# A change to a kernel

A Trainium2 kernel in Tile for eight cores. Each change is traced through the code before it is run; then its result is given, and at the end why.

## The inputs

From the reference program:

~~~python
kernel_name = 'mk_decoder_postln_d1_seqx_r8_79860c'
~~~

The reference program's inputs, by name, type and shape, before any split over the cores:

~~~text
x: bfloat16 [16, 56, 512]
ctx_4096: bfloat16 [16, 1500, 512]
L0_attn_norm_w: bfloat16 [512]
L0_attn_in_proj_w: bfloat16 [18560, 512]
L0_attn_conv_w: bfloat16 [10240, 4]
L0_attn_conv_b: bfloat16 [10240]
L0_attn_dt_bias: bfloat16 [128]
L0_attn_A_log: bfloat16 [128]
L0_attn_Dp: bfloat16 [128]
L0_attn_gnorm_w: bfloat16 [8192]
L0_attn_out_proj_w: bfloat16 [512, 8192]
L0_ffn_W_base: bfloat16 [512, 512]
L0_ffn_b_base: bfloat16 [512]
L0_ffn_W_router: bfloat16 [8, 512]
L0_ffn_lora_A: bfloat16 [8, 16, 512]
L0_ffn_lora_B: bfloat16 [8, 512, 16]
~~~

## The kernel

This version passes the check below. Lines that stand in the diff are not repeated here, as marked.

~~~python
# ... lines 1 to 5 stand in the diff
ET = mybir.EngineType
bf = mybir.dt.bfloat16
f32 = mybir.dt.float32
GROUPS = [list(range(8))]
EPS = 1e-5
LNEXP = "natural_log_exp_and_others"
def input_shard_spec():
    return {}
def kernel(tc, ins, outs):
    nc = tc.nc
    V, A, G, T, SY = nc.vector, nc.scalar, nc.gpsimd, nc.tensor, nc.sync
    ins = {k: v[tuple(slice(None) for _ in v.shape)] for k, v in ins.items()}
    x = ins["x"]
    ctx = ins["ctx_4096"]
    W = ins["L0_attn_in_proj_w"]
    out = outs[0]
    with (
        tc.tile_pool(name="const", bufs=1) as cp,
        tc.tile_pool(name="work", bufs=2) as wp,
        tc.tile_pool(name="psum", bufs=8, space=bass.MemoryType.PSUM) as pp,
        tc.manual_schedule(engines={ET.PE, ET.Activation, ET.DVE, ET.Pool, ET.SP}),
# ... lines 27 to 45 stand in the diff
        for q in range(1, 4):
            Wh.append(loadT(f"Wh{q}", pid * 1024 + 8192 + 256 * q, 256))
            Wg.append(loadT(f"Wg{q}", pid * 1024 + 256 * q, 256))
        WoT = cp.tile([128, 8, 512], bf, name="WoT")
# ... lines 50 to 56 stand in the diff
        LB = cp.tile([128, 512], bf, name="LB")
        for h in range(2):
            src = ctx[bass.ds(pid + 8 * h, 1)].rearrange("o s d -> (o s) d")
            SY.dma_start_transpose(out=KT[h][:, :, 0:1488], in_=src[0:1488, :])
# ... lines 61 to 89 stand in the diff
        G.dma_start(out=cb[:, 0:8], in_=cbd[bass.ds(pidg * 1024, 1024)].rearrange("(k p) -> p k", p=128))
        dpt = cp.tile([128, 8], bf, name="dpt")
        dps = ins["L0_attn_Dp"][bass.ds(pidg * 16, 16)].rearrange("(k two) -> two k", two=2)
        for i in range(2):
# ... lines 94 to 115 stand in the diff
        bb = cp.tile([1, 512], bf, name="bb")
        def mk_diag(eng, j):
            eng.tensor_tensor(
                out=diag[j][:],
                in0=ident[:].unsqueeze(1).to_broadcast([128, 4, 128]),
                in1=cw[:, j, :].unsqueeze(2).to_broadcast([128, 4, 128]),
# ... lines 122 to 154 stand in the diff
            A.activation(out=az[:], in_=az[:], func=AF.Ln, bias=1.0)
            V.scalar_tensor_tensor(out=dt[h][:], in0=z[:], scalar=0.0, in1=az[:], op0=OP.max, op1=OP.add)
# ... lines 157 to 175 stand in the diff
            if kind == "B":
                return WB, 0, 8
# ... lines 178 to 197 stand in the diff
        def s_conv(it):
# ... lines 199 to 214 stand in the diff
            h, k = it
            hid = st[it]["hid"]
# ... lines 217 to 223 stand in the diff
                in1=dt[h][:, :, 2 * k : 2 * k + 2].unsqueeze(3).to_broadcast([112, 4, 2, 64]),
# ... lines 225 to 264 stand in the diff
            lnt = wp.tile([128, 448], f32, name="ln", bufs=1)
            A.activation(out=lnt[:], in_=pss[h][:], func=AF.Ln, scale=1.0 / 1024, bias=epsc[:])
# ... lines 267 to 275 stand in the diff
                in0=po[:].rearrange("p (s t) -> p s t", s=8),
                in1=rs[:].rearrange("p (s t) -> p s t", s=8),
                op=OP.mult,
            )
        def a2a(h):
            tile_mesh_alltoall_device(
                tc,
                recvs[h][:].rearrange("p r o t -> p r (o t)"),
# ... lines 284 to 293 stand in the diff
            V.bn_stats(out=s6[lo : lo + n], in_=src)
            mv = wp.tile([128, 2], f32, name="bmv")
            V.bn_aggr(out=mv[lo : lo + n], in_=s6[lo : lo + n])
            r = wp.tile([128, 1], f32, name="brs")
            A.activation(out=r[lo : lo + n], in_=mv[lo : lo + n, 1:2], func=AF.Ln, bias=epsc[lo : lo + n])
            A.activation(out=r[lo : lo + n], in_=r[lo : lo + n], func=AF.Exp, scale=-0.5)
            return mv, r
        def norm(dst, src, mv, r, n, lo=0):
# ... lines 302 to 371 stand in the diff
            V.reciprocal(out=rS[:], in_=tot[:])
            z2 = wp.tile([128, 512], f32, name="z2", bufs=1)
            V.scalar_tensor_tensor(out=z2[:], in0=Z[:], scalar=rS[:], in1=x1[:], op0=OP.mult, op1=OP.add)
# ... lines 375 to 391 stand in the diff
            V.max(out=m8[:], in_=H[:, 128:136])
            n1 = wp.tile([128, 1], f32, name="n1")
            V.tensor_scalar(out=n1[:], in0=m8[:, 0:1], scalar1=-1.0, scalar2=None, op0=OP.mult)
            e = wp.tile([128, 8], f32, name="e")
            A.activation(out=e[:], in_=H[:, 128:136], func=AF.Exp, bias=n1[:])
            we = wp.tile([128, 8], f32, name="we")
            den = wp.tile([128, 1], f32, name="den")
            V.scalar_tensor_tensor(out=we[:], in0=H[:, 128:136], scalar=m8[:, 1:2], in1=e[:], op0=OP.is_ge, op1=OP.mult, accum_out=den[:])
            V.reciprocal(out=den[:], in_=den[:])
            V.tensor_scalar(out=we[:], in0=we[:], scalar1=den[:], scalar2=2.0, op0=OP.mult, op1=OP.mult)
            hw = wp.tile([128, 8, 16], bf, name="hw")
            V.tensor_tensor(out=hw[:], in0=H[:, 0:128].rearrange("p (e r) -> p e r", e=8), in1=we[:].unsqueeze(2).to_broadcast([128, 8, 16]), op=OP.mult)
            pw = ps([128, 128], bf)
            T.transpose(pw[:], hw[:].rearrange("p e r -> p (e r)"), ident[:])
            hwT = wp.tile([128, 128], bf, name="hwT")
            V.tensor_copy(out=hwT[:], in_=pw[:])
            T.matmul(F[:], lhsT=hwT[:], rhs=LB[:], start=False, stop=True)
# ... lines 409 to 430 stand in the diff
        def load_ffn():
            G.dma_start(out=wr[:], in_=ins["L0_ffn_W_router"][:, :])
            for oc in range(4):
                G.dma_start(out=lbn[:, oc], in_=ins["L0_ffn_lora_B"][:, oc * 128 : oc * 128 + 128, :].rearrange("e p r -> p e r"))
            G.dma_start(out=bb[:], in_=ins["L0_ffn_b_base"].unsqueeze(0))
        def ffn_weights():
            p = ps([128, 4, 8], bf)
            for d in range(4):
                T.transpose(p[:, d, :], wr[:, d * 128 : d * 128 + 128], ident[0:8, 0:8])
            V.tensor_copy(out=RA[:, :, 128:136], in_=p[:])
            p = ps([128, 512], bf)
            for oc in range(4):
# ... lines 443 to 542 stand in the diff
~~~

## The check

Each version is built for the chip and then run in the instruction-level simulator with its race detector on. The run must end, and the outputs must be finite and agree with the reference within bounds. A version can fail by a data race, a semaphore race, a deadlock, NaN or inf, wrong values, a read of memory that it has not written, or a refusal by the build. The simulator fills memory that was never written with NaN and refuses most reads of bytes that still belong to an earlier tile. Tile gives a tile its slot at its first write; tiles of one tag take their slots in the order in which the code first writes them, while other ready work may be reordered; a deadlock over slots is found when the kernel is built.

## Change 1, to the kernel above

~~~diff
--- before.py
+++ after.py
@@ -1,5 +1,5 @@
 from concourse import bass, mybir
-from concourse.kernels.custom_comms.mesh import tile_mesh_allgather_device, tile_mesh_alltoall_device
+from concourse.kernels.custom_comms.mesh import tile_mesh_alltoall_device
 AF = mybir.ActivationFunctionType
 OP = mybir.AluOpType
 AX = mybir.AxisListType
@@ -27,19 +27,41 @@
     ):
         def ps(shape, dt=f32, name="ps"):
             return pp.tile(shape, dt, name=name, tag="ps")
+        ones = cp.tile([128, 512], bf, name="ones")
+        V.memset(ones[:], 1.0)
+        ident = cp.tile([128, 128], bf, name="ident")
+        G.memset(ident[:], 0.0)
+        U = cp.tile([112, 112], bf, name="U")
+        V.memset(U[:], 1.0)
+        mCB = cp.tile([112, 112], bf, name="mCB")
+        V.memset(mCB[:], 1.0)
+        epsc = cp.tile([128, 1], f32, name="epsc")
+        V.memset(epsc[:], EPS)
+        one1 = cp.tile([1, 1], f32, name="one1")
+        V.memset(one1[:], 1.0)
+        nX = 6
+        Xs = [cp.tile([128, 8, 60], bf, name=f"X{i}") for i in range(nX)]
+        for t in Xs:
+            V.memset(t[:, :, 0:4], 0.0)
+        junk = ps([128, 512])
+        for _ in range(11):
+            T.matmul(junk[:], lhsT=ones[:, 0:128], rhs=ones[:], start=True, stop=True)
+        nw = cp.tile([128, 4], bf, name="nw")
+        A.dma_start(out=nw[:], in_=ins["L0_attn_norm_w"].rearrange("(k p) -> p k", p=128))
         xT = [cp.tile([128, 4, 448], bf, name=f"xT{h}") for h in range(2)]
-        hT = [cp.tile([128, 4, 448], bf, name=f"hT{h}") for h in range(2)]
+        xn = cp.tile([128, 4, 448], bf, name="xn")
         def load_xT(h):
             SY.dma_start_transpose(out=xT[h][:], in_=x[8 * h : 8 * h + 8].rearrange("b s d -> (b s) d"))
         load_xT(0)
+        pida = nc.scalar.partition_id()
         pid = nc.sync.partition_id()
-        def loadT(name, row0, n):
+        def loadT(name, row0, n, eng=SY):
             t = cp.tile([128, 4, n], bf, name=name)
-            SY.dma_start_transpose(out=t[:], in_=W[bass.ds(row0, n), :])
+            eng.dma_start_transpose(out=t[:], in_=W[bass.ds(row0, n), :])
             return t
-        WB = loadT("WB", pid * 128 + 16384, 128)
+        WB = loadT("WB", pida * 128 + 16384, 128, A)
+        WC = loadT("WC", pida * 128 + 17408, 128, A)
         Wdt = loadT("Wdt", pid * 16 + 18432, 16)
-        WC = loadT("WC", pid * 128 + 17408, 128)
         Wh = [loadT("Wh0", pid * 1024 + 8192, 256)]
         load_xT(1)
         Wg = [loadT("Wg0", pid * 1024, 256)]
@@ -50,7 +72,10 @@
         SY.dma_start_transpose(out=WoT[:], in_=ins["L0_attn_out_proj_w"][:, bass.ds(pid * 1024, 1024)])
         KT = [cp.tile([128, 4, 1504], bf, name=f"KT{h}") for h in range(2)]
         KTt = [cp.tile([128, 4, 16], bf, name=f"KTt{h}") for h in range(2)]
-        VV = [cp.tile([128, 2, 6, 512], bf, name=f"VV{h}") for h in range(2)]
+        Mraw = cp.tile([128, 4 * 1792], bf, name="Mraw")
+        M = [Mraw[0:112, q * 1792 : (q + 1) * 1792].rearrange("p (a i) -> p a i", a=16) for q in range(4)]
+        VV0 = cp.tile([128, 2, 6, 512], bf, name="VV0")
+        VV = [VV0[:], Mraw[:, 0:6144].rearrange("p (g c d) -> p g c d", g=2, c=6)]
         xo = cp.tile([128, 512], bf, name="xo")
         RA = cp.tile([128, 4, 144], bf, name="RA")
         WbT = cp.tile([128, 4, 512], bf, name="WbT")
@@ -61,29 +86,21 @@
             SY.dma_start_transpose(out=KTt[h][:], in_=src[1484:1500, :])
         SY.dma_start_transpose(out=RA[:, :, 0:128], in_=ins["L0_ffn_lora_A"].rearrange("e r d -> (e r) d"))
         SY.dma_start_transpose(out=WbT[:], in_=ins["L0_ffn_W_base"][:, :])
-        nw = cp.tile([128, 4], bf, name="nw")
-        A.dma_start(out=nw[:], in_=ins["L0_attn_norm_w"].rearrange("(k p) -> p k", p=128))
-        ident = cp.tile([128, 128], bf, name="ident")
-        G.memset(ident[:], 0.0)
         G.affine_select(out=ident[:], in_=ident[:], pattern=[[-1, 128]], compare_op=OP.not_equal, fill=1.0, base=0, channel_multiplier=1)
+        G.affine_select(out=mCB[:], in_=mCB[:], pattern=[[1, 112]], compare_op=OP.is_ge, fill=0.0, base=0, channel_multiplier=-1)
+        G.affine_select(out=mCB[:, 56:112], in_=mCB[:, 56:112], pattern=[[0, 56]], compare_op=OP.is_ge, fill=0.0, base=-56, channel_multiplier=1)
+        G.affine_select(out=U[:], in_=U[:], pattern=[[-1, 112]], compare_op=OP.is_gt, fill=0.0, base=0, channel_multiplier=1)
+        G.affine_select(out=U[:, 0:56], in_=U[:, 0:56], pattern=[[0, 56]], compare_op=OP.is_ge, fill=0.0, base=55, channel_multiplier=-1)
         pidg = nc.gpsimd.partition_id()
         cw = cp.tile([128, 10, 4], bf, name="cw")
         cb = cp.tile([128, 10], bf, name="cb")
         cwd, cbd = ins["L0_attn_conv_w"], ins["L0_attn_conv_b"]
+        for j, base in ((8, 8192), (9, 9216)):
+            G.dma_start(out=cw[:, j, :], in_=cwd[bass.ds(pidg * 128 + base, 128), :])
         alog = cp.tile([112, 16], bf, name="alog")
         G.dma_start(out=alog[:], in_=ins["L0_attn_A_log"][bass.ds(pidg * 16, 16)].unsqueeze(0).to_broadcast([112, 16]))
         dtb = cp.tile([112, 16], bf, name="dtb")
         G.dma_start(out=dtb[:], in_=ins["L0_attn_dt_bias"][bass.ds(pidg * 16, 16)].unsqueeze(0).to_broadcast([112, 16]))
-        U = cp.tile([112, 112], bf, name="U")
-        V.memset(U[:], 1.0)
-        G.affine_select(out=U[:], in_=U[:], pattern=[[-1, 112]], compare_op=OP.is_gt, fill=0.0, base=0, channel_multiplier=1)
-        G.affine_select(out=U[:, 0:56], in_=U[:, 0:56], pattern=[[0, 56]], compare_op=OP.is_ge, fill=0.0, base=55, channel_multiplier=-1)
-        mCB = cp.tile([112, 112], bf, name="mCB")
-        V.memset(mCB[:], 1.0)
-        G.affine_select(out=mCB[:], in_=mCB[:], pattern=[[1, 112]], compare_op=OP.is_ge, fill=0.0, base=0, channel_multiplier=-1)
-        G.affine_select(out=mCB[:, 56:112], in_=mCB[:, 56:112], pattern=[[0, 56]], compare_op=OP.is_ge, fill=0.0, base=-56, channel_multiplier=1)
-        for j, base in ((8, 8192), (9, 9216)):
-            G.dma_start(out=cw[:, j, :], in_=cwd[bass.ds(pidg * 128 + base, 128), :])
         G.dma_start(out=cw[:, 0:8, :], in_=cwd[bass.ds(pidg * 1024, 1024), :].rearrange("(k p) f -> p k f", p=128))
         for j, base in ((8, 8192), (9, 9216)):
             G.dma_start(out=cb[:, j : j + 1], in_=cbd[bass.ds(pidg * 128 + base, 128)].unsqueeze(1))
@@ -94,22 +111,15 @@
             G.dma_start(out=dpt[64 * i : 64 * i + 64, :], in_=dps[i : i + 1, :].to_broadcast([64, 8]))
         gw = cp.tile([128, 8], bf, name="gw")
         G.dma_start(out=gw[:], in_=ins["L0_attn_gnorm_w"][bass.ds(pidg * 1024, 1024)].rearrange("(k p) -> p k", p=128))
-        ones = cp.tile([128, 128], bf, name="ones")
-        V.memset(ones[:], 1.0)
-        epsc = cp.tile([128, 1], f32, name="epsc")
-        V.memset(epsc[:], EPS)
-        nX = 4
-        Xs = [cp.tile([128, 8, 60], bf, name=f"X{i}") for i in range(nX)]
-        for t in Xs:
-            V.memset(t[:, :, 0:4], 0.0)
         nwf = cp.tile([128, 4], f32, name="nwf")
-        cwf = None
+        cwf = cp.tile([128, 10, 4], f32, name="cwf")
         cbf = cp.tile([128, 10], f32, name="cbf")
         gwf = cp.tile([128, 8], f32, name="gwf")
         dpf = cp.tile([128, 8], f32, name="dpf")
         triX = cp.tile([112, 56, 16], bf, name="triX")
         diag = [cp.tile([128, 4, 128], bf, name=f"diag{j}") for j in range(10)]
         Aneg = cp.tile([112, 16], f32, name="Aneg")
+        ident2 = cp.tile([128, 128], bf, name="ident2")
         SI = cp.tile([128, 64], bf, name="SI")
         SIf = cp.tile([128, 64], f32, name="SIf")
         SW = cp.tile([128, 128], f32, name="SW")
@@ -122,33 +132,34 @@
                 op=OP.mult,
             )
         dt = [cp.tile([112, 4, 16], f32, name=f"dt{h}") for h in range(2)]
-        rsb = [cp.tile([128, 448], f32, name="rsb")] * 2
-        M = [[cp.tile([112, 16, 112], bf, name=f"M{h}_{q}") for q in range(4)] for h in range(1)] * 2
-        L = [cp.tile([112, 4, 16, 56], bf, name="L")] * 2
+        rsb = cp.tile([128, 448], f32, name="rsb")
+        L = cp.tile([112, 4, 16, 56], bf, name="L")
         send = cp.tile([128, 8, 4, 56], bf, name="send")
         recvs = [cp.tile([128, 8, 4, 56], bf, name=f"recv{h}") for h in range(2)]
-        def prep_a(h, eng):
+        hT = xT
+        def rms_sq(h):
             s2 = wp.tile([128, 4, 448], bf, name="s2", bufs=1)
-            if eng is V:
-                V.tensor_tensor(out=s2[:], in0=xT[h][:], in1=xT[h][:], op=OP.mult)
-            else:
-                A.activation(out=s2[:], in_=xT[h][:], func=AF.Square)
+            return s2
+        def rms_scale(s2):
             p = ps([128, 448])
-            for d in range(4):
-                T.matmul(p[:], lhsT=ones[:], rhs=s2[:, d, :], start=d == 0, stop=d == 3)
+            for d in (2, 3, 0, 1):
+                T.matmul(p[:], lhsT=ones[:, 0:128], rhs=s2[:, d, :], start=d == 2, stop=d == 1)
             lnt = wp.tile([128, 448], f32, name="ln", bufs=1)
             A.activation(out=lnt[:], in_=p[:], func=AF.Ln, scale=1.0 / 512, bias=epsc[:])
-            A.activation(out=rsb[h][:], in_=lnt[:], func=AF.Exp, scale=-0.5)
-        def prep_b(h):
-            for d in range(4):
-                V.scalar_tensor_tensor(out=hT[h][:, d, :], in0=xT[h][:, d, :], scalar=nwf[:, d : d + 1], in1=rsb[h][:], op0=OP.mult, op1=OP.mult)
-        def dts(h):
+            A.activation(out=rsb[:], in_=lnt[:], func=AF.Exp, scale=-0.5)
+        def dt_mm(src):
             p = ps([112, 4, 16])
             for q in range(4):
                 for d in range(4):
-                    T.matmul(p[:, q, :], lhsT=hT[h][:, d, q * 112 : q * 112 + 112], rhs=Wdt[:, d, :], start=d == 0, stop=d == 3)
+                    T.matmul(p[:, q, :], lhsT=src[:, d, q * 112 : q * 112 + 112], rhs=Wdt[:, d, :], start=d == 0, stop=d == 3)
+            return p
+        def dts(h, p, rst=None):
             z = wp.tile([112, 4, 16], f32, name="z")
-            V.tensor_tensor(out=z[:], in0=p[:], in1=dtb[:].unsqueeze(1).to_broadcast([112, 4, 16]), op=OP.add)
+            if rst is not None:
+                V.tensor_tensor(out=z[:], in0=p[:], in1=rst[:].unsqueeze(2).to_broadcast([112, 4, 16]), op=OP.mult)
+                V.tensor_tensor(out=z[:], in0=z[:], in1=dtb[:].unsqueeze(1).to_broadcast([112, 4, 16]), op=OP.add)
+            else:
+                V.tensor_tensor(out=z[:], in0=p[:], in1=dtb[:].unsqueeze(1).to_broadcast([112, 4, 16]), op=OP.add)
             az = wp.tile([112, 4, 16], f32, name="az")
             V.scalar_tensor_tensor(out=az[:], in0=z[:], scalar=-1.0, in1=z[:], op0=OP.mult, op1=OP.max)
             A.activation(out=az[:], in_=az[:], func=AF.Exp, scale=-1.0)
@@ -157,19 +168,20 @@
             aa = wp.tile([112, 4, 16], bf, name="aa")
             V.tensor_tensor(out=aa[:], in0=dt[h][:], in1=Aneg[:].unsqueeze(1).to_broadcast([112, 4, 16]), op=OP.mult)
             return aa
-        def segs(h, aa):
-            for q in range(4):
-                am = wp.tile([112, 56, 16], bf, name="am")
-                V.tensor_tensor(
-                    out=am[:],
-                    in0=aa[:, q, :].unsqueeze(1).to_broadcast([112, 56, 16]),
-                    in1=triX[:],
-                    op=OP.mult,
-                )
-                for e in range(2):
-                    p = ps([112, 8, 56])
-                    T.matmul(p[:], lhsT=U[:], rhs=am[:].rearrange("p i a -> p a i")[:, e * 8 : e * 8 + 8, :], start=True, stop=True)
-                    A.activation(out=L[h][:, q, e * 8 : e * 8 + 8, :], in_=p[:], func=AF.Exp)
+        def seg(q, aa, eng):
+            am = wp.tile([112, 56, 16], bf, name="am")
+            eng.tensor_tensor(
+                out=am[:],
+                in0=aa[:, q, :].unsqueeze(1).to_broadcast([112, 56, 16]),
+                in1=triX[:],
+                op=OP.mult,
+            )
+            return am
+        def seg_exp(q, am):
+            for e in range(2):
+                p = ps([112, 8, 56])
+                T.matmul(p[:], lhsT=U[:], rhs=am[:].rearrange("p i a -> p a i")[:, e * 8 : e * 8 + 8, :], start=True, stop=True)
+                A.activation(out=L[:, q, e * 8 : e * 8 + 8, :], in_=p[:], func=AF.Exp)
         st = {}
         xctr = [0]
         def wsel(kind):
@@ -178,20 +190,20 @@
             if kind == "C":
                 return WC, 0, 9
             return Wh[kind // 2], (kind % 2) * 128, kind
-        def proj(h, w, c0):
+        def proj(src, w, c0):
             p = ps([128, 448])
             for d in range(4):
-                T.matmul(p[:], lhsT=w[:, d, c0 : c0 + 128], rhs=hT[h][:, d, :], start=d == 0, stop=d == 3)
+                T.matmul(p[:], lhsT=w[:, d, c0 : c0 + 128], rhs=src[:, d, :], start=d == 0, stop=d == 3)
             return p
-        def s_proj(it):
+        def s_proj(it, raw=False):
             h, kind = it
             w, c0, j = wsel(kind)
-            p = proj(h, w, c0)
+            p = proj(xn if raw else hT[h], w, c0)
             X = Xs[xctr[0] % nX]
             xctr[0] += 1
             src = p[:].rearrange("p (b t) -> p b t", b=8)
-            if kind in ("B", "C") or xctr[0] % 2:
-                V.tensor_copy(out=X[:, :, 4:60], in_=src)
+            if raw:
+                V.tensor_tensor(out=X[:, :, 4:60], in0=src, in1=rsb[:].rearrange("p (b t) -> p b t", b=8), op=OP.mult)
             else:
                 A.copy(out=X[:, :, 4:60], in_=src)
             st[it] = {"X": X}
@@ -199,16 +211,28 @@
             h, kind = it
             _, _, j = wsel(kind)
             X = st[it]["X"]
-            pc = ps([128, 448])
-            for i in range(4):
-                T.matmul(pc[:].rearrange("p (b t) -> p b t", b=8), lhsT=diag[j][:, i, :], rhs=X[:, :, 1 + i : 57 + i], start=i == 0, stop=i == 3)
-            hid = wp.tile([128, 448], bf, name="hid", bufs=4)
-            A.activation(out=hid[:], in_=pc[:], func=AF.Silu, bias=cbf[:, j : j + 1])
+            if it in DVE_CONV:
+                acc = wp.tile([128, 8, 56], f32, name="acc")
+                V.tensor_scalar(out=acc[:], in0=X[:, :, 1:57], scalar1=cwf[:, j, 0:1], scalar2=None, op0=OP.mult)
+                for i in range(1, 4):
+                    V.scalar_tensor_tensor(out=acc[:], in0=X[:, :, 1 + i : 57 + i], scalar=cwf[:, j, i : i + 1], in1=acc[:], op0=OP.mult, op1=OP.add)
+                src = acc[:].rearrange("p b t -> p (b t)")
+            else:
+                pc = ps([128, 448])
+                for i in range(4):
+                    T.matmul(pc[:].rearrange("p (b t) -> p b t", b=8), lhsT=diag[j][:, i, :], rhs=X[:, :, 1 + i : 57 + i], start=i == 0, stop=i == 3)
+                src = pc[:]
+            st[it]["pc"] = src
+        def s_silu(it):
+            h, kind = it
+            j = wsel(kind)[2]
+            hid = wp.tile([128, 448], bf, name="hid", bufs=7)
+            A.activation(out=hid[:], in_=st[it].pop("pc"), func=AF.Silu, bias=cbf[:, j : j + 1])
             st[it]["hid"] = hid
         def s_gate(it):
             h, k = it
-            pg = proj(h, Wg[k // 2], (k % 2) * 128)
-            sg = wp.tile([128, 448], bf, name="sg", bufs=4)
+            pg = proj(hT[h], Wg[k // 2], (k % 2) * 128)
+            sg = wp.tile([128, 448], bf, name="sg", bufs=6)
             A.activation(out=sg[:], in_=pg[:], func=AF.Silu)
             st[it]["sg"] = sg
         def s_tr(it):
@@ -217,7 +241,7 @@
             pt = ps([112, 4, 128], bf)
             for q in range(4):
                 T.transpose(pt[:, q, :], hid[:, q * 112 : q * 112 + 112], ident[:])
-            hd = wp.tile([112, 4, 2, 64], bf, name="hd", bufs=3)
+            hd = wp.tile([112, 4, 2, 64], bf, name="hd", bufs=5)
             V.tensor_tensor(
                 out=hd[:],
                 in0=pt[:].rearrange("p q (a b) -> p q a b", a=2),
@@ -225,40 +249,40 @@
                 op=OP.mult,
             )
             st[it]["hd"] = hd
-        def s_Y(it):
+        def s_Y(it, sq_eng=None):
             h, k = it
             s = st[it]
             py = ps([128, 448])
             for q in range(4):
                 for e in range(2):
-                    T.matmul(py[64 * e : 64 * e + 64, q * 112 : q * 112 + 112], lhsT=s["hd"][:, q, e, :], rhs=M[h][q][:, 2 * k + e, :], start=True, stop=True)
+                    T.matmul(py[64 * e : 64 * e + 64, q * 112 : q * 112 + 112], lhsT=s["hd"][:, q, e, :], rhs=M[q][:, 2 * k + e, :], start=True, stop=True)
             y1 = wp.tile([128, 448], bf, name="y1")
             V.scalar_tensor_tensor(out=y1[:], in0=s["hid"][:], scalar=dpf[:, k : k + 1], in1=py[:], op0=OP.mult, op1=OP.add)
             yy = wp.tile([128, 448], bf, name="yy", bufs=11)
             V.tensor_tensor(out=yy[:], in0=y1[:], in1=s["sg"][:], op=OP.mult)
             sq = wp.tile([128, 448], bf, name="sq", bufs=3)
-            G.tensor_tensor(out=sq[:], in0=yy[:], in1=yy[:], op=OP.mult)
+            (sq_eng or G).tensor_tensor(out=sq[:], in0=yy[:], in1=yy[:], op=OP.mult)
             s["yy"], s["sq"] = yy, sq
         pss = {}
         def s_ss(it):
             h, k = it
             if k == 0:
                 pss[h] = ps([128, 448])
-            T.matmul(pss[h][:], lhsT=ones[:], rhs=st[it]["sq"][:], start=k == 0, stop=k == 7)
-        def cbM(h, eng):
+            T.matmul(pss[h][:], lhsT=ones[:, 0:128], rhs=st[it]["sq"][:], start=k == 0, stop=k == 7)
+        def cbM(h):
             Bt, Ct = st[(h, "B")]["hid"], st[(h, "C")]["hid"]
+            p = ps([112, 4, 112])
+            cbm = wp.tile([112, 4, 112], bf, name="cbm", bufs=1)
             for q in range(4):
-                p = ps([112, 112])
-                T.matmul(p[:], lhsT=Bt[:, q * 112 : q * 112 + 112], rhs=Ct[:, q * 112 : q * 112 + 112], start=True, stop=True)
-                cbm = wp.tile([112, 112], bf, name="cbm", bufs=4)
-                V.tensor_tensor(out=cbm[:], in0=p[:], in1=mCB[:], op=OP.mult)
-                st[(h, "cbm", q)] = cbm
+                T.matmul(p[:, q, :], lhsT=Bt[:, q * 112 : q * 112 + 112], rhs=Ct[:, q * 112 : q * 112 + 112], start=True, stop=True)
+            V.tensor_tensor(out=cbm[:], in0=p[:], in1=mCB[:].unsqueeze(1).to_broadcast([112, 4, 112]), op=OP.mult)
+            st[(h, "cbm")] = cbm
         def mkM(h, q, eng):
-            cbm = st[(h, "cbm", q)]
+            cbm = st[(h, "cbm")]
             eng.tensor_tensor(
-                out=M[h][q][:].rearrange("p a (b i) -> p a b i", b=2),
-                in0=L[h][:, q].unsqueeze(2).to_broadcast([112, 16, 2, 56]),
-                in1=cbm[:].rearrange("p (b i) -> p b i", b=2).unsqueeze(1).to_broadcast([112, 16, 2, 56]),
+                out=M[q].rearrange("p a (b i) -> p a b i", b=2),
+                in0=L[:, q].unsqueeze(2).to_broadcast([112, 16, 2, 56]),
+                in1=cbm[:, q].rearrange("p (b i) -> p b i", b=2).unsqueeze(1).to_broadcast([112, 16, 2, 56]),
                 op=OP.mult,
             )
         def gnorm(h):
@@ -267,9 +291,9 @@
             rs = wp.tile([128, 448], f32, name="rsg", bufs=1)
             A.activation(out=rs[:], in_=lnt[:], func=AF.Exp, scale=-0.5)
             return rs
-        def outp(h, po, oc, ks, first, last):
+        def outp(h, po, oc, ks):
             for k in ks:
-                T.matmul(po[:], lhsT=WoT[:, k, oc * 128 : oc * 128 + 128], rhs=st[(h, k)]["yy"][:], start=first and k == ks[0], stop=last and k == ks[-1])
+                T.matmul(po[:], lhsT=WoT[:, k, oc * 128 : oc * 128 + 128], rhs=st[(h, k)]["yy"][:], start=k == 0, stop=k == 7)
         def evac_out(h, po, oc, rs):
             V.tensor_tensor(
                 out=send[:, :, oc, :],
@@ -284,10 +308,11 @@
                 send[:].rearrange("p r o t -> p r (o t)"),
                 replica_groups=GROUPS,
             )
-        q2 = cp.tile([128, 512], bf, name="q2")
         x2b = cp.tile([128, 512], bf, name="x2b")
         x1 = cp.tile([128, 512], f32, name="x1")
         Pt = [cp.tile([128, 768], bf, name=f"P{h}") for h in range(2)]
+        qTs = [cp.tile([128, 4, 64], bf, name=f"qT{h}") for h in range(2)]
+        qlo = [cp.tile([128, 4, 64], bf, name=f"qlo{h}") for h in range(2)]
         jt = {}
         def ln_stats(src, n, lo=0):
             s6 = wp.tile([128, 6], f32, name="bst")
@@ -302,70 +327,90 @@
             V.tensor_scalar(out=dst, in0=src, scalar1=mv[lo : lo + n, 0:1], scalar2=r[lo : lo + n], op0=OP.subtract, op1=OP.mult)
         def at_ln(h):
             r, lo = recvs[h], 64 * h
-            idh = ident[lo : lo + 56, lo : lo + 56]
-            z = ps([128, 512])
-            zz = z[lo : lo + 56, :]
-            T.matmul(zz, lhsT=idh, rhs=xo[lo : lo + 56, :], start=True, stop=False)
-            for R in range(8):
-                for oc in range(4):
-                    T.matmul(z[lo : lo + 56, oc * 128 : oc * 128 + 128], lhsT=r[:, R, oc, :], rhs=ident[:], start=False, stop=False, skip_group_check=True)
-            T.matmul(zz, lhsT=idh, rhs=xo[lo : lo + 56, :], start=False, stop=True)
-            mv, rr = ln_stats(zz, 56, lo)
-            norm(q2[lo : lo + 56, :], zz, mv, rr, 56, lo)
-            norm(x1[lo : lo + 56, :], zz, mv, rr, 56, lo)
+            z = ps([128, 4, 56])
+            T.matmul(z[:], lhsT=ident[:], rhs=r[:, 0], start=True, stop=False)
+            for d in range(4):
+                T.matmul(z[:, d, :], lhsT=xo[lo : lo + 56, d * 128 : d * 128 + 128], rhs=ident2[lo : lo + 56, lo : lo + 56], start=False, stop=False, skip_group_check=True)
+            for R in range(1, 8):
+                T.matmul(z[:], lhsT=ident[:], rhs=r[:, R], start=False, stop=R == 7)
+            zq = wp.tile([128, 4, 2, 56], bf, name="zq")
+            V.tensor_copy(out=zq[:, :, 0, :], in_=z[:])
+            A.activation(out=zq[:, :, 1, :], in_=z[:], func=AF.Square)
+            p = ps([128, 2, 56])
+            for d in range(4):
+                T.matmul(p[:], lhsT=ones[:, 0:128], rhs=zq[:, d], start=d == 0, stop=d == 3)
+            mean = wp.tile([128, 56], f32, name="mean")
+            V.tensor_scalar(out=mean[:], in0=p[:, 0, :], scalar1=1.0 / 512, scalar2=None, op0=OP.mult)
+            m2 = wp.tile([128, 56], f32, name="m2")
+            V.tensor_tensor(out=m2[:], in0=mean[:], in1=mean[:], op=OP.mult)
+            V.scalar_tensor_tensor(out=m2[:], in0=p[:, 1, :], scalar=1.0 / 512, in1=m2[:], op0=OP.mult, op1=OP.subtract)
+            A.activation(out=m2[:], in_=m2[:], func=AF.Ln, bias=epsc[:])
+            A.activation(out=m2[:], in_=m2[:], func=AF.Exp, scale=-0.5)
+            dd = wp.tile([128, 4, 56], f32, name="dd")
+            V.tensor_tensor(out=dd[:], in0=z[:], in1=mean[:].unsqueeze(1).to_broadcast([128, 4, 56]), op=OP.subtract)
+            V.tensor_tensor(out=qTs[h][:, :, 0:56], in0=dd[:], in1=m2[:].unsqueeze(1).to_broadcast([128, 4, 56]), op=OP.mult)
+            jt[h, "ln"] = dd, m2
+        def at_x1(h):
+            lo = 64 * h
+            dd, m2 = jt[h, "ln"]
+            G.tensor_tensor(out=dd[:], in0=dd[:], in1=m2[:].unsqueeze(1).to_broadcast([128, 4, 56]), op=OP.mult)
+            G.tensor_tensor(out=qlo[h][:, :, 0:56], in0=dd[:], in1=qTs[h][:, :, 0:56], op=OP.subtract)
+        def at_x1t(h):
+            lo = 64 * h
+            p = ps([128, 512])
+            for d in range(4):
+                for i, src in enumerate((qTs[h], qlo[h])):
+                    T.matmul(p[lo : lo + 64, d * 128 : d * 128 + 128], lhsT=src[:, d, :], rhs=ident[:], start=i == 0, stop=i == 1)
+            A.copy(out=x1[lo : lo + 64, :], in_=p[lo : lo + 64, :])
+        CH = ((0, 384), (384, 750))
         def at_score(h):
             lo = 64 * h
-            p = ps([128, 4, 64], bf)
-            for d in range(4):
-                T.transpose(p[:, d, :], q2[lo : lo + 64, d * 128 : d * 128 + 128], ident[lo : lo + 64, lo : lo + 64])
-            qT = wp.tile([128, 4, 64], bf, name="qT")
-            V.tensor_copy(out=qT[:], in_=p[:])
-            S = [ps([128, 375]) for _ in range(2)]
-            mx = wp.tile([128, 2], f32, name="mx")
-            for c in range(2):
+            qT = qTs[h]
+            S = [ps([128, b - a]) for a, b in CH]
+            nmx = wp.tile([128, 2], f32, name="mx")
+            for c, (a, b) in enumerate(CH):
                 for d in range(4):
                     for g in range(2):
-                        k0 = g * 750 + c * 375
-                        T.matmul(S[c][64 * g : 64 * g + 64, :], lhsT=qT[:, d, :], rhs=KT[h][:, d, k0 : k0 + 375], start=d == 0, stop=d == 3)
-                V.reduce_max(out=mx[:, c : c + 1], in_=S[c][:], axis=AX.X)
-            m = wp.tile([128, 1], f32, name="m")
-            V.tensor_tensor(out=m[:], in0=mx[:, 0:1], in1=mx[:, 1:2], op=OP.max)
+                        T.matmul(S[c][64 * g : 64 * g + 64, :], lhsT=qT[:, d, :], rhs=KT[h][:, d, g * 750 + a : g * 750 + b], start=d == 0, stop=d == 3)
+                V.tensor_reduce(out=nmx[:, c : c + 1], in_=S[c][:], axis=AX.X, op=OP.max, negate=True)
             nm = wp.tile([128, 1], f32, name="nm")
-            V.tensor_scalar(out=nm[:], in0=m[:], scalar1=-1.0, scalar2=None, op0=OP.mult)
+            V.tensor_tensor(out=nm[:], in0=nmx[:, 0:1], in1=nmx[:, 1:2], op=OP.min)
             P = Pt[h]
             ss = wp.tile([128, 2], f32, name="ss")
-            for c in range(2):
-                A.activation(out=P[:, 375 * c : 375 * c + 375], in_=S[c][:], func=AF.Exp, bias=nm[:], accum_out=ss[:, c : c + 1])
+            for c, (a, b) in enumerate(CH):
+                A.activation(out=P[:, a:b], in_=S[c][:], func=AF.Exp, bias=nm[:], accum_out=ss[:, c : c + 1])
             pm = ps([128, 1])
-            T.matmul(pm[:], lhsT=SW[:], rhs=m[:], start=True, stop=True)
+            T.matmul(pm[:], lhsT=SW[:], rhs=nm[:], start=True, stop=True)
             mm = wp.tile([128, 1], f32, name="mm")
-            V.tensor_tensor(out=mm[:], in0=m[:], in1=pm[:], op=OP.max)
-            V.tensor_tensor(out=mm[:], in0=m[:], in1=mm[:], op=OP.subtract)
+            V.scalar_tensor_tensor(out=mm[:], in0=pm[:], scalar=nm[:], in1=nm[:], op0=OP.min, op1=OP.subtract)
             f = wp.tile([128, 1], f32, name="f")
             A.activation(out=f[:], in_=mm[:], func=AF.Exp)
             jt[h] = (P, ss, f)
         def at_pv(h):
             P, ss, f = jt[h]
             lo = 64 * h
-            pt = ps([128, 6, 128], bf)
-            for c in range(6):
-                T.transpose(pt[:, c, :], P[:, c * 128 : c * 128 + 128], ident[:])
             PT = wp.tile([128, 6, 128], bf, name="PT")
-            V.tensor_copy(out=PT[:], in_=pt[:])
+            for i in range(2):
+                pt = ps([128, 3, 128], bf)
+                for c in range(3):
+                    T.transpose(pt[:, c, :], P[:, (3 * i + c) * 128 : (3 * i + c) * 128 + 128], ident[:])
+                V.tensor_copy(out=PT[:, 3 * i : 3 * i + 3], in_=pt[:])
+            fs = wp.tile([128, 1], f32, name="fs")
+            V.scalar_tensor_tensor(out=fs[:], in0=ss[:, 0:1], scalar=ss[:, 1:2], in1=f[:], op0=OP.add, op1=OP.mult)
+            if "Z" not in jt:
+                jt["Z"], jt["tot"] = ps([128, 512]), ps([128, 1])
+            Z, tot = jt["Z"], jt["tot"]
             O = ps([128, 512])
             for c in range(6):
                 for g in range(2):
                     T.matmul(O[64 * g : 64 * g + 64, :], lhsT=PT[:, c, 64 * g : 64 * g + 64], rhs=VV[h][:, g, c, :], start=c == 0, stop=c == 5)
-            fs = wp.tile([128, 1], f32, name="fs")
-            V.tensor_tensor(out=fs[:], in0=ss[:, 0:1], in1=ss[:, 1:2], op=OP.add)
-            V.tensor_tensor(out=fs[:], in0=fs[:], in1=f[:], op=OP.mult)
+                if c == 3:
+                    T.matmul(tot[lo : lo + 64, :], lhsT=SIf[:], rhs=fs[:], start=True, stop=True)
             Oc = wp.tile([128, 512], bf, name="Oc")
-            V.tensor_scalar(out=Oc[:], in0=O[:], scalar1=f[:], scalar2=None, op0=OP.mult)
-            if "Z" not in jt:
-                jt["Z"], jt["tot"] = ps([128, 512]), ps([128, 1])
-            Z, tot = jt["Z"], jt["tot"]
-            T.matmul(tot[lo : lo + 64, :], lhsT=SIf[:], rhs=fs[:], start=True, stop=True)
-            T.matmul(Z[lo : lo + 64, :], lhsT=SI[:], rhs=Oc[:], start=True, stop=True)
+            V.tensor_scalar(out=Oc[:, 0:256], in0=O[:, 0:256], scalar1=f[:], scalar2=None, op0=OP.mult)
+            A.mul(out=Oc[:, 256:512], in_=O[:, 256:512], mul=f[:])
+            T.matmul(Z[lo : lo + 64, 0:256], lhsT=SI[:], rhs=Oc[:, 0:256], start=True, stop=True)
+            T.matmul(Z[lo : lo + 64, 256:512], lhsT=SI[:], rhs=Oc[:, 256:512], start=True, stop=True)
         def ffn():
             Z, tot = jt["Z"], jt["tot"]
             rS = wp.tile([128, 1], f32, name="rS")
@@ -375,17 +420,17 @@
             mv, rr = ln_stats(z2[:], 128)
             norm(x2b[:], z2[:], mv, rr, 128)
             x2 = x1
-            norm(x2[:], z2[:], mv, rr, 128)
             p = ps([128, 4, 128], bf)
             for d in range(4):
                 T.transpose(p[:, d, :], x2b[:, d * 128 : d * 128 + 128], ident[:])
             xT2 = wp.tile([128, 4, 128], bf, name="x2T", bufs=1)
             V.tensor_copy(out=xT2[:], in_=p[:])
+            norm(x2[:], z2[:], mv, rr, 128)
             H = ps([128, 136])
             for d in range(4):
                 T.matmul(H[:], lhsT=xT2[:, d, :], rhs=RA[:, d, 0:136], start=d == 0, stop=d == 3)
             F = ps([128, 512])
-            T.matmul(F[:], lhsT=ones[0:1, :], rhs=bb[:], start=True, stop=False)
+            T.matmul(F[:], lhsT=ones[0:1, 0:128], rhs=bb[:], start=True, stop=False)
             for d in range(4):
                 T.matmul(F[:], lhsT=xT2[:, d, :], rhs=WbT[:, d, :], start=False, stop=False)
             m8 = wp.tile([128, 8], f32, name="m8")
@@ -409,22 +454,29 @@
             z3 = z2
             V.tensor_tensor(out=z3[:], in0=F[:], in1=x2[:], op=OP.add)
             mv, rr = ln_stats(z3[:], 128)
-            fin = q2
-            norm(fin[:], z3[:], mv, rr, 128)
-            every = VV[0][:].rearrange("p g c d -> p (g c) d")[:, 0:8, :]
-            tile_mesh_allgather_device(tc, every, fin[:], "R p c -> S p R c", replica_groups=GROUPS)
-            for h in range(2):
-                (SY if h == 0 else A).dma_start(out=out[8 * h : 8 * h + 8].rearrange("r s d -> s r d"), in_=every[64 * h : 64 * h + 56])
+            fin = wp.tile([128, 2, 256], bf, name="fin", bufs=1)
+            ev = VV0[:].rearrange("p g c d -> p (g c d)")
+            every = [ev[:, j * 2048 : j * 2048 + 2048].rearrange("p (r c) -> p r c", r=8) for j in range(2)]
+            with tc.collective(replica_groups=GROUPS, shared_outs=every, sems=2) as cc:
+                for j in range(2):
+                    norm(fin[:, j], z3[:, j * 256 : j * 256 + 256], mv, rr, 128)
+                    cc.remote_dma_broadcast_einops(every[j], fin[:, j], remote_sem=cc.sems[j], repeat="R p c -> S p R c")
+                for j in range(2):
+                    cc.wait_inc(cc.sems[j], 16, acquire=[every[j]])
+            for j in range(2):
+                for h in range(2):
+                    (SY if h == 0 else A).dma_start(out=out[8 * h : 8 * h + 8, :, j * 256 : j * 256 + 256].rearrange("r s d -> s r d"), in_=every[j][64 * h : 64 * h + 56])
         def late_loads():
             for h in range(2):
                 G.tensor_copy(out=KT[h][:, :, 1488:1500], in_=KTt[h][:, :, 4:16])
-        def load_v(h):
+        def load_v(h, eng, p):
             G.memset(VV[h][96:128, :, 5, :], 0.0)
-            srcg = ctx[bass.ds(pidg + 8 * h, 1)].rearrange("o s d -> (o s) d")
+            srcg = ctx[bass.ds(p + 8 * h, 1)].rearrange("o s d -> (o s) d")
             for g in range(2):
                 s = srcg[750 * g : 750 * g + 640, :]
-                G.dma_start(out=VV[h][:, g, 0:5, :], in_=s.rearrange("(c p) d -> p c d", p=128))
-                G.dma_start(out=VV[h][0:110, g, 5, :], in_=srcg[750 * g + 640 : 750 * g + 750, :])
+                eng.dma_start(out=VV[h][:, g, 0:5, :], in_=s.rearrange("(c p) d -> p c d", p=128))
+                eng.dma_start(out=VV[h][0:110, g, 5, :], in_=srcg[750 * g + 640 : 750 * g + 750, :])
+        def load_xo(h):
             G.dma_start(out=xo[64 * h : 64 * h + 56, :], in_=x[bass.ds(pidg + 8 * h, 1)].rearrange("o s d -> (o s) d"))
         wr = cp.tile([8, 512], bf, name="wr")
         lbn = cp.tile([128, 4, 8, 16], bf, name="lbn")
@@ -443,100 +495,148 @@
                 T.transpose(p[:, oc * 128 : oc * 128 + 128], lbn[:, oc].rearrange("p e r -> p (e r)"), ident[:])
             V.tensor_copy(out=LB[:], in_=p[:])
             V.tensor_tensor(out=SI[:], in0=ident[:, 0:64], in1=ident[:, 64:128], op=OP.add)
+            V.tensor_tensor(out=ident2[:], in0=ident[:], in1=ident[:], op=OP.add)
             V.tensor_copy(out=SIf[:], in_=SI[:])
             V.tensor_copy(out=SW[:, 0:64], in_=ident[:, 64:128])
             V.tensor_copy(out=SW[:, 64:128], in_=ident[:, 0:64])
+        DVE_CONV = {(0, 3), (0, 5), (1, 1), (1, 3), (1, 5)}
         A.preload_act_table_set(LNEXP)
         V.tensor_copy(out=nwf[:], in_=nw[:])
-        prep_a(0, V)
         tri = wp.tile([112, 56], bf, name="tri", bufs=1)
         V.tensor_tensor(out=tri[:], in0=mCB[:, 0:56], in1=mCB[:, 56:112], op=OP.add)
         V.tensor_copy(out=triX[:], in_=tri[:].unsqueeze(2).to_broadcast([112, 56, 16]))
+        s2 = rms_sq(0)
+        V.tensor_scalar(out=xn[:, 0, :], in0=xT[0][:, 0, :], scalar1=nwf[:, 0:1], scalar2=None, op0=OP.mult)
+        V.tensor_scalar(out=xn[:, 1, :], in0=xT[0][:, 1, :], scalar1=nwf[:, 1:2], scalar2=None, op0=OP.mult)
+        A.activation(out=s2[:, 0:2], in_=xT[0][:, 0:2], func=AF.Square)
+        V.tensor_tensor(out=s2[:, 2:4], in0=xT[0][:, 2:4], in1=xT[0][:, 2:4], op=OP.mult)
+        V.tensor_scalar(out=xn[:, 2, :], in0=xT[0][:, 2, :], scalar1=nwf[:, 2:3], scalar2=None, op0=OP.mult)
+        V.tensor_scalar(out=xn[:, 3, :], in0=xT[0][:, 3, :], scalar1=nwf[:, 3:4], scalar2=None, op0=OP.mult)
+        rms_scale(s2)
         A.activation(out=Aneg[:], in_=alog[:], func=AF.Exp)
         V.tensor_scalar(out=Aneg[:], in0=Aneg[:], scalar1=-1.0, scalar2=None, op0=OP.mult)
-        prep_b(0)
         mk_diag(V, 8)
+        s_proj((0, "B"), True)
+        pd0 = dt_mm(xn)
+        pr = ps([112, 4])
+        for q in range(4):
+            T.matmul(pr[:, q : q + 1], lhsT=rsb[0:1, q * 112 : q * 112 + 112], rhs=one1[:], start=True, stop=True)
+        rst = wp.tile([112, 4], f32, name="rst", bufs=1)
+        V.tensor_copy(out=rst[:], in_=pr[:])
+        aa = dts(0, pd0, rst)
+        s_proj((0, "C"), True)
+        ams = [seg(0, aa, V), seg(1, aa, V)]
+        seg_exp(0, ams[0])
+        seg_exp(1, ams[1])
         mk_diag(V, 9)
         V.tensor_copy(out=cbf[:], in_=cb[:])
-        V.tensor_copy(out=dpf[:], in_=dpt[:])
+        V.tensor_tensor(out=hT[0][:], in0=xn[:], in1=rsb[:].unsqueeze(1).to_broadcast([128, 4, 448]), op=OP.mult)
+        for q in (2, 3):
+            seg_exp(q, seg(q, aa, V))
+        s2 = rms_sq(1)
+        G.tensor_tensor(out=s2[:], in0=xT[1][:], in1=xT[1][:], op=OP.mult)
         for j in range(8):
             mk_diag(G, j)
-        G.memset(q2[32:64, :], 0.0)
-        G.memset(q2[96:128, :], 0.0)
-        G.memset(x1[32:64, :], 0.0)
-        G.memset(x1[96:128, :], 0.0)
         for t in Pt:
             G.memset(t[:, 750:768], 0.0)
-        load_v(0)
-        load_v(1)
+        for h in range(2):
+            G.memset(qTs[h][:, :, 56:64], 0.0)
+            G.memset(qlo[h][:, :, 56:64], 0.0)
+        load_v(0, G, pidg)
+        load_xo(0)
+        load_xo(1)
         load_ffn()
-        aa = dts(0)
-        s_proj((0, "B"))
-        s_proj((0, "C"))
-        segs(0, aa)
+        s_proj((0, 0))
         s_conv((0, "B"))
         s_conv((0, "C"))
-        s_proj((0, 0))
-        cbM(0, V)
+        rms_scale(s2)
+        s_silu((0, "B"))
+        s_silu((0, "C"))
+        cbM(0)
+        V.tensor_copy(out=cwf[:], in_=cw[:])
+        V.tensor_copy(out=dpf[:], in_=dpt[:])
         for q in range(4):
             mkM(0, q, V)
-        seq = [(0, k) for k in range(8)] + [(1, "B"), (1, "C")] + [(1, k) for k in range(8)]
+        seq = [(0, k) for k in range(6)] + [(1, "B"), (1, "C"), (0, 6), (0, 7)] + [(1, k) for k in range(8)]
         n = len(seq)
+        at = lambda i: seq[i] if 0 <= i < n else None
         isk = lambda i: 0 <= i < n and isinstance(seq[i][1], int)
-        po0 = {}
-        for i in range(1, n + 4):
+        ysched = {i + 3: [i] for i in range(n)}
+        ysched[3] = []
+        ysched[4] = [0, 1]
+        pos = {}
+        i01 = seq.index((0, 7))
+        i10 = seq.index((1, 0))
+        for i in range(1, n + 6):
+            if i == 2:
+                for d in range(4):
+                    V.scalar_tensor_tensor(out=hT[1][:, d, :], in0=xT[1][:, d, :], scalar=nwf[:, d : d + 1], in1=rsb[:], op0=OP.mult, op1=OP.mult)
             if i == 3:
                 late_loads()
-            if i == 4:
-                A.preload_act_table_set(LNEXP)
-                prep_a(1, V)
-                prep_b(1)
-                aa = dts(1)
-                segs(1, aa)
                 V.tensor_copy(out=gwf[:], in_=gw[:])
                 for k in range(8):
                     V.tensor_scalar(out=WoT[:, k, :], in0=WoT[:, k, :], scalar1=gwf[:, k : k + 1], scalar2=None, op0=OP.mult)
-            if i == 7:
+            if i == 5:
                 ffn_weights()
-            if i < n:
+            if at(i):
                 s_proj(seq[i])
-            if 0 <= i - 1 < n:
+            if at(i - 1):
                 s_conv(seq[i - 1])
+                if seq[i - 1] not in DVE_CONV:
+                    s_silu(seq[i - 1])
+            if isk(i - 2):
+                s_tr(seq[i - 2])
             if isk(i - 1):
                 s_gate(seq[i - 1])
-                s_tr(seq[i - 1])
-            if isk(i - 2):
-                s_Y(seq[i - 2])
-            if i == n + 2:
-                pos = [ps([128, 448]) for _ in range(4)]
-                for oc in range(4):
-                    outp(1, pos[oc], oc, list(range(7)), True, False)
-            if isk(i - 4):
-                s_ss(seq[i - 4])
-            if i == 11:
-                cbM(1, V)
+                if seq[i - 1] in DVE_CONV:
+                    s_silu(seq[i - 1])
+            for y in ysched.get(i, []):
+                if isk(y):
+                    s_Y(seq[y], V if seq[y][1] == 7 else None)
+            if isk(i - 5):
+                s_ss(seq[i - 5])
+            if i == i01 + 2:
+                A.preload_act_table_set(LNEXP)
+                pd1 = dt_mm(hT[1])
+                aa1 = dts(1, pd1)
+                for q in range(4):
+                    seg_exp(q, seg(q, aa1, G))
+                cbM(1)
+                for oc in range(2):
+                    pos[oc] = ps([128, 448])
+                    outp(0, pos[oc], oc, range(7))
+            if i == i01 + 3:
                 for q in range(4):
                     mkM(1, q, V)
-            if i == 11:
-                A.preload_act_table_set(LNEXP)
+            if i == i01 + 5:
                 rs0 = gnorm(0)
-            if 11 <= i <= 14:
-                oc = i - 11
-                po = ps([128, 448])
-                outp(0, po, oc, list(range(8)), True, True)
-                evac_out(0, po, oc, rs0)
-                if oc == 3:
-                    a2a(0)
+                for oc in range(4):
+                    if oc < 2:
+                        outp(0, pos[oc], oc, [7])
+                    else:
+                        pos[oc] = ps([128, 448])
+                        outp(0, pos[oc], oc, range(8))
+                    evac_out(0, pos[oc], oc, rs0)
+                a2a(0)
+            if i == n + 2:
+                load_v(1, SY, pid)
+                for oc in range(4):
+                    pos[oc] = ps([128, 448])
+                    outp(1, pos[oc], oc, range(7))
         A.preload_act_table_set(LNEXP)
         rs1 = gnorm(1)
         for oc in range(4):
-            outp(1, pos[oc], oc, [7], False, True)
+            outp(1, pos[oc], oc, [7])
             evac_out(1, pos[oc], oc, rs1)
         a2a(1)
         at_ln(0)
+        at_x1(0)
         at_score(0)
+        at_x1t(0)
         at_pv(0)
         at_ln(1)
+        at_x1(1)
         at_score(1)
+        at_x1t(1)
         at_pv(1)
         ffn()
~~~

### Trace

1. The diff, hunk by hunk.
- Imports: the all-gather helper goes.
- Setup: `ones` grows to [128,512]; the masks' memsets move up; `one1`, `nX = 6`, eleven `junk` matmuls and `xn` are new; WB and WC load by transpose from ACT.
- Storage: `Mraw` holds both `M` and `VV[1]`; `VV0` is alone; `cwf`, `ident2` are new; `rsb` and `L` are single; `hT = xT`.
- RMS, dt and seg: split into pieces; the first B, C and dt use raw `xn`.
- Conv: some on DVE; `s_silu` split off; hid 7, sg 6, hd 5 buffers; one `cbm`.
- Attention: `at_ln` in transposed layout, `qTs`/`qlo`, chunks 384/366, negated maxima, `Z` halves.
- End: a two-half broadcast through `tc.collective` into `VV0`.
- Main order: new `seq`, `ysched`, `pos`; `load_v(1, SY, pid)` late.

2. Do transposes from two queues collide? The order is SP `load_xT(0)`, ACT WB and WC, SP Wdt and on. The Trainium skill's DMA page says two transposing streams in flight corrupt each other. Tile serializes them by dependency, and the waits run SP to ACT to SP with no cycle. ACT uses `pida`, SP `pid`, Pool `pidg`. Closed.

3. Does `hT = xT` lose data? `xT[0]` is read by the four `xn` writes and both halves of s2, all before `V.tensor_tensor(out=hT[0][:], in0=xn[:], in1=rsb...`. `xT[1]` is squared on Pool, then overwritten in place at i=2; its first reader as hT is `s_proj((1,"B"))` at i=6. The single `rsb` is rewritten by the second `rms_scale`, written after the raw B and C, `pr` and hT[0] have read it. Ordered.

4. Is the raw dt right? `dt_mm(xn)` gives [112,4,16] without the token scale. `pr[:, q]` multiplies rsb[0:1, q*112..] (K=1, M=112) by 1.0, the scale of token q*112+p. Both operands are fp32. Then z = p*rst + dtb. Each `pr` group is one matmul, so a later start loses no partial sum. Equal to the old value.

5. Does `seq` hold its order? Indices: 0-5 are (0,0..5), 6 B, 7 C, 8 (0,6), 9 (0,7), 10-17 (1,0..7); n=18, i01=9.
- i=4: Y for 0 and 1, whose transposes ran at i=2 and 3.
- i=11: `dts(1)` writes dt[1]; `s_tr((1,0))` runs at i=12. hids B and C exist since i=7 and 8, and `cbM(1)` reads them. `outp(0, .., range(7))` needs yy(0,6), made by Y(8) earlier in i=11.
- i=12: Y(9) reads M, then `mkM(1)` overwrites it. Y(10) follows at 13.
- i=14: `s_ss(9)` closes pss[0] before `gnorm(0)`; yy(0,7) dates from i=12.
- i=20: Y(17) reads M, then `load_v(1)` reuses Mraw. `range(7)` needs yy(1,6), from i=19.
- i=22: `s_ss(17)` closes pss[1]; the loop runs to 23.

6. Do work tags run out?
- yy (11): at i=14 there are 8 of h=0 plus (1,0) and (1,1), ten live; h=0 is released in that trip.
- sq (3): at i=5 indices 0, 1, 2 live, then `s_ss(0)` frees one; the pattern repeats.
- hid (7): around i=11 B, C, 8, 9, 10 live, five.
- hd stays at three or fewer, sg at four or fewer. `am` (2): `ams` holds exactly two, consumed before the next.

7. Do eight PSUM slots suffice? i=11: pss[0], pos[0], pos[1] and one or two short tiles. i=14: pss[0], four pos at most. i=20: pss[1] and four pos. Tail: Z and tot stay; at_score(1) adds S×2 and pm; at_pv adds pt and O. All stay below 8. In at_pv O is written first, then tot, then Z; none waits on a later release.

8. Does SBUF fit? Mraw takes 14336 B, VV0 12288.
Constants, in order: ones to nw 7584; xT, xn 10752; WB, WC, Wdt 2176; Wh, Wg, WoT 24576; KT, KTt 24320; Mraw, VV0 26624; xo, RA, WbT, LB 7296; small weights and fp32 copies 576; triX, diag, Aneg, ident2 12352; SI, SIf, SW 896; bb, dt, rsb 3328; L, send, recv 17920; x2b, x1, Pt, qTs, qlo 8192; wr, lbn 2048. Sum 148640.
Work: s2, ln 5376; z, az, rst, aa 1312; am, acc 7168; hid, sg, hd 16768; y1, yy, sq 14336; cbm, rsg, statistics 2880; zq, mean, m2, dd 4480; attention scalars, PT, Oc 5504; rS, z2, x2T 3136; ffn small, hw, hwT 1344; fin, tri 1152. Sum 63456.
With small tiles padded to 32 B the total is 212096 of about 212992 (208 KiB). It fits by 896 B. The margin is thin, and scratch inside the collective helpers is unseen.

9. Mraw as VV: M uses partitions 0-111 and VV[1] all 128, columns 0-6143. Pool zeroes 96:128 of chunk 5, then SP writes rows 0:110, so every row `at_pv(1)` reads is written; Tile orders the overlap with M's last reads. Closed.

10. `at_ln`: recv is [feature, R, oc, t], so `ident` with `r[:, R]` sums R into [128,4,56]. The residual uses lhsT xo[lo:lo+56, 128 columns] and rhs 2I; the old code added xo twice. Start is on R=0 over all 224 columns, so later matmuls accumulate by the Trainium skill's PSUM page. Ones over `zq` yields sum and sum of squares; variance is E[z²]−mean², in bf16 terms, within ordinary tolerance. DVE and ACT both read z's bank; that PSUM page makes simultaneous reads a collision, and Tile serializes same-bank pairs.

11. `at_x1t`: columns 56:64 of qTs and qlo are zeroed by Pool, so all 128 rows of x1 are written; hi+lo restores precision. No reader of the removed `q2` remains.

12. Scores: top key 750+750=1500, inside 1504. The g groups interleave but lie in different quadrants, whose bits the PSUM page keeps independent. nm = min(−m0, −m1); mm = min(pm, nm) − nm = m − max. Correct sign. P columns 750:768 are zeroed.

13. Z halves: the second `start=True` clears bits, not the finished first half's data. tot accumulates nothing across calls. Correct. ACT's `mul=f[:]` is a per-partition pointer.

14. DVE conv: taps 1+i:57+i match the diagonal matmul; `cwf` is copied after every cw DMA and before the loop. X columns 0:4 are zero in all six buffers. Silu follows in the same trip, before `s_tr`.

15. Output: every[j] is 2048 elements of VV0 (4096 of 6144); fin halves are separate columns. `shared_outs=every` covers reuse after `at_pv(0)`, and `wait_inc(.., 16, acquire=...)` precedes the output DMAs. How increments add to 16 is inside the collective and not printed; it cannot be faulted from these lines.

16. No fault follows from the printed lines. The riskiest access is remote writes into VV0 while a slower peer may still read V; `shared_outs=every` is the closing line, and the tight SBUF total comes next. The forecast is a pass, with doubt resting on the collective's semaphore count and the space margin.

Verdict before the run: it passes the check (chance of passing: 77 in 100).

### Result

The version passed the check.

## Why change 1 passed

A near version was refused by the build:

~~~text
ValueError: Not enough space for pool "work" with 62.84375 kb per partition, max_allocated=0 in MemoryType.SB. There was 62.6875 kb per partition left
Pool allocated at kernel.py:30
~~~

From that version to this one:

~~~diff
--- before.py
+++ after.py
@@ -227,5 +227,5 @@
             h, kind = it
             j = wsel(kind)[2]
-            hid = wp.tile([128, 448], bf, name="hid", bufs=8)
+            hid = wp.tile([128, 448], bf, name="hid", bufs=7)
             A.activation(out=hid[:], in_=st[it].pop("pc"), func=AF.Silu, bias=cbf[:, j : j + 1])
             st[it]["hid"] = hid
~~~

The tightest point is SBUF, and it is closed by `hid = wp.tile([128, 448], bf, name="hid", bufs=7)`. One hid buffer is 448 × 2 = 896 B per partition.

With `bufs=8` the message gives 62.84375 KiB (64352 B) wanted for pool "work" against 62.6875 KiB (64192 B) left, 160 B too many. One buffer fewer needs 63456 B and leaves 736 B. The rule comes from the message: all tags of a pool, each times its `bufs`, must fit in what the const pool leaves. The room comes from this change's storage edits, such as `Mraw` holding both `M` and `VV[1]`.

Seven buffers also suffice for the rotation. The most hids live at once is five, near i=11: (1,"B"), (1,"C"), (0,6), (0,7) and (1,0). `cbM(1)` and Y for (0,6) then release three, so no first write has to wait on a later release.

For the final push into `VV0`, each of 8 senders adds 2 to the receiver's semaphore, which makes the 16 of `cc.wait_inc(cc.sems[j], 16, acquire=[every[j]])`. The wait only declares the gain, and the later output DMAs that read `every[j]` are what wait. Its readiness handshake, behind `shared_outs=every`, is not printed. No chip run is shown.

The trace in hindsight. The forecast was right. Step 8 decided it: its work sum of 63456 B is exactly the near version's 64352 B less one 896 B buffer. Its "It fits by 896 B" is false: 64192 B were left, so the slack is 736 B. The listed const tiles do add to 148640 B, which leaves 160 B of the assumed 212992 B unexplained; by the trace's figures `bufs=8` would have fitted exactly, yet it was refused. Step 6's five live hids recount correctly. Step 15 left open how 16 arises: 8 senders times 2. That step and step 16 rested on `shared_outs=every`, whose handshake is unprinted; the result settles it for the simulator only. The pass also settles the space doubt.

To carry over. When a change adds constants and deepens buffer rotations in a nearly full SBUF, add every tag's bytes times `bufs`, and treat a margin below one buffer as unproven, since bytes outside the printed tiles can be missing.
